# A change to a kernel

A Trainium2 kernel in raw Bass. Each change is traced through the code before it is run; then its result is given, and at the end why.

## The inputs

From the reference program:

~~~python
kernel_name = 'mk_hybrid_d1_jaxref_r8_591ad9'
~~~

The reference program's inputs, by name, type and shape:

~~~text
L0_attn_a_hidden_states: float32 [8, 512, 128]
L0_attn_a_ln_weight: float32 [128]
L0_attn_a_ln_bias: float32 [128]
L0_attn_a_k_weight: float32 [512, 128]
L0_attn_a_q_weight: float32 [512, 128]
L0_attn_a_bias: float32 [128]
L0_attn_b_w_qkv: float32 [384, 128]
L0_attn_b_w_out: float32 [128, 128]
L0_ffn_gate_w: float32 [128, 8]
L0_ffn_gate_b: float32 [8]
L0_ffn_w1: float32 [8, 128, 512]
L0_ffn_b1: float32 [8, 512]
L0_ffn_w2: float32 [8, 512, 128]
L0_ffn_b2: float32 [8, 128]
L0_ffn_ws1: float32 [128, 512]
L0_ffn_bs1: float32 [512]
L0_ffn_ws2: float32 [512, 128]
L0_ffn_bs2: float32 [128]
~~~

## The kernel

This version passes the check below. Parts that the changes do not touch are left out, as marked.

~~~python
from contextlib import ExitStack
import numpy as np
import concourse.bass as bass
from concourse import mybir
ALU = mybir.AluOpType
ACT = mybir.ActivationFunctionType
F32 = mybir.dt.float32
F16 = mybir.dt.float16
BF16 = mybir.dt.bfloat16
U32 = mybir.dt.uint32
I32 = mybir.dt.int32
AX = mybir.AxisListType
RMAX = bass.bass_isa.ReduceOp.max
P = 128
LN_EPS = 1e-5
HEADS, HEAD_DIM = 16, 8
E = 8
TPG = 4
# ... lines 19 to 25 stand in the diff
def wait(engine, semaphore, value):
    if isinstance(value, int) and value <= 0:
        return
    engine.wait_ge(semaphore, value)
def settle(engine, passed):
    engine.sem_inc(passed, 1)
def steps(engine, count, unroll, parts, table=None):
    most = max(lag for lag, _ in parts)
    first = unroll * (1 + -(-max(0, most - 1) // unroll)) if unroll > 2 else 2 * -(-(most + 1) // 2)
    loops = max(0, (count - first) // unroll)
    def straight(s):
        for lag, part in parts:
            u = s - lag
            if 0 <= u < count:
                part(u, u // unroll, u % unroll, *(table(u, 1) if table else ()))
    if loops < 2:
        for s in range(count + most):
            straight(s)
        return
    for s in range(first):
        straight(s)
    with engine.Fori(0, loops) as i:
        if table:
            known = table(i * unroll + (first - most), unroll + most)
        for k in range(unroll):
            for lag, part in parts:
                c = (k - lag) % unroll
                h = i + (first + k - lag - c) // unroll
                part(h * unroll + c, h, c, *([known[k - lag + most]] if table else ()))
    for s in range(first + loops * unroll, count + most):
        straight(s)
def build(nc, x_in, ln_w, ln_b, k_w, q_w, a_bias, w_qkv, w_out, gate_w, gate_b,
          w1, b1, w2, b2, ws1, bs1, ws2, bs2, out):
    B, S, D = x_in.shape
    NG = B * S // GT
    NT = NG * TPG
    TOK = NT * P
    assert D == P and S == GT
    REGION = TOK + RU
    UNITS = (2 * TOK + E * (RU - 1)) // RU
    UNITS = -(-UNITS // 4) * 4
    SPARE = UNITS - 2 * TOK // RU
# ... lines 68 to 74 stand in the diff
        def sb(name, shape, dt=F32):
            return ctx.enter_context(nc.sbuf_tensor(name, shape, dt))
        def sem(name):
            return ctx.enter_context(nc.semaphore(name))
        X = sb("X", [P, NT, D])
        big = sb("big", [P, NA * 1024])
        w1_stage = big[:, 0:WE]
        w2_stage = big[:, WE:2 * WE]
# ... lines 83 to 92 left out
        W1H, W1L = sb("W1H", [P, WE], F16), sb("W1L", [P, WE], F16)
        W2H, W2L = sb("W2H", [P, WE], F16), sb("W2L", [P, WE], F16)
        KW, KT, QW = sb("KW", [P, HB, D]), sb("KT", [P, HB * P]), sb("QW", [P, HB, D])
        WQKV, WQKVT = sb("WQKV", [P, 3, D]), sb("WQKVT", [P, 3 * D])
        WO, WOT = sb("WO", [P, D]), sb("WOT", [P, D])
        GWT, GB = sb("GWT", [P, E]), sb("GB", [P, E])
        GS = sb("GS", [P, 2, E], F16)
# ... lines 100 to 104 left out
        identh = sb("identh", [P, P], F16)
        onesb, before = sb("onesb", [P, P], BF16), sb("before", [P, P], BF16)
# ... lines 107 to 109 left out
        unit_no = sb("unit_no", [P, UNITS])
        iota_i = sb("iota_i", [P, UNITS], I32)
        dest = sb("dest", [P, NT, 2], I32)
        halfneg, quarter, tiny = sb("halfneg", [P, 1]), sb("quarter", [P, 1]), sb("tiny", [P, 1])
        amax, amaxr = sb("amax", [P, 4]), sb("amaxr", [P, 4])
# ... lines 115 to 120 stand in the diff
        RS, VA, VB, EST = (sb(n, [P, NT]) for n in ("RS", "VA", "VB", "EST"))
        PB = sb("PB", [P, 2, HB, GT])
        quarters = PB[:].rearrange("p r b t -> p (r b t)")
        XN = quarters[:, 0:2 * GT].rearrange("p (r t d) -> p r t d", r=2, t=TPG)
# ... lines 125 to 133 left out
        XHL = carve([2 * TPG * ROW]).bitcast(F16).rearrange("p (r t c n) -> p r t c n", r=2, t=TPG, c=2)
        HF = SC
        pad_rows = carve([PADS * RS_TILES * ROW // 2]).bitcast(F16).rearrange("p (e r n) -> p e r n",
# ... lines 137 to 141 left out
        CBS, CT = carve([2, TPG, E + 1]), carve([2, TPG, P])[0:E + 1]
        SLQ = sb("SLQ", [P, 2, TPG, 2], U32)
        GW = sb("GW", [P, NT, 2])
        CB = sb("CB", [P, NT, E + 1])
        DD, TH = sb("DD", [P, NT]), sb("TH", [P, NT])
        IXF, SLF = sb("IXF", [P, NT, 2]), sb("SLF", [P, NT, 2])
# ... lines 148 to 153 left out
        URI = sb("URI", [P, UNITS], I32)
        UW, UB = sb("UW", [P, UNITS], I32), sb("UB", [P, UNITS], I32)
        routing_at = carved[0]
        LG, MX = carve([NT, E]), carve([NT, 8])
        IX = carve([NT, 8]).bitcast(U32)
        OH, CB2, EX, PLACE = carve([2, NT, E]), carve([2, NT, E]), carve([E, NT]), carve([NT, E])
        SLT = CB2
        assert carved[0] <= NA * 1024, carved[0]
        carved[0] = routing_at
        XG = carve([4 * ROW]).bitcast(F16).rearrange("p (u r n) -> p u r n", u=4, r=RS_TILES)
# ... lines 164 to 169 stand in the diff
        QF, KF = carve([2, GT]), carve([2, TPG, D])
        QP, KP = carve([2, GT]), carve([2, TPG, D])
        QM, KM = YSQ, RN
        VF = carve([2, TPG, D + 1])
# ... lines 174 to 176 left out
        OT = carve([2, GT])
        assert carved[0] <= NA * 1024, carved[0]
        PA = [ctx.enter_context(nc.psum_tensor(f"PA{i}", [P, 1024], F32)) for i in range(2)]
        PBk = [ctx.enter_context(nc.psum_tensor(f"PB{i}", [P, 512], F32)) for i in range(2)]
        PC = [ctx.enter_context(nc.psum_tensor(f"PC{i}", [P, 512], F32)) for i in range(2)]
        a_read = [sem(f"a_read{i}") for i in range(2)]
        b_read = [sem(f"b_read{i}") for i in range(2)]
        c_read = [sem(f"c_read{i}") for i in range(2)]
# ... lines 185 to 190 left out
        for layer in range(2):
            if layer:
                USES.append(("linear", (3 * per, 3 * per), (2 * per, 2 * per), (2 * per, 2 * per)))
            USES += [(f"gate{layer}", (0, 0), (per, per), (per, per)),
                     (f"route{layer}", (0, 0), (0, 0), (1, 1)),
                     (f"shared{layer}", (NA // 2, NA // 2), (per, per), (per, per)),
                     (f"routed{layer}", (half_units,) * 2, (half_units,) * 2, (half_units,) * 2)]
# ... lines 198 to 202 left out
                n += rings["ABC".index(ring)][slot]
            raise ValueError(part)
# ... lines 205 to 211 stand in the diff
            s_ready u_ready r_ready c_ready w_ready v_ready z_ready
            at_ready sq_ready p3_ready s6_ready p9_ready o_ready ss_ready rx_ready
            xh_ready xl_ready xt_ready gate_ready route_step pm_ready counts_ready places_ready
            gap_ready th_ready routed_out_ready rows_ready
# ... lines 216 to 222 stand in the diff
        s = {n: sem(n) for n in names}
        ROUTE_STEPS = 2 * NT + 13
# ... lines 225 to 229 left out
        scattered = [s[f"scattered{i}"] for i in range(2)]
# ... lines 231 to 243 left out
        def _(sp):
            sp.dma_start(X[:, 0:NT // 2, :], x_view[:, 0:NT // 2, :]).then_inc(s["x_loaded"], 16)
            sp.dma_start(X[:, NT // 2:NT, :], x_view[:, NT // 2:NT, :]).then_inc(s["x_loaded"], 16)
            sp.dma_start(KW[:], k_w.rearrange("(b p) d -> p b d", p=P)).then_inc(s["kw_loaded"], 16)
# ... lines 248 to 254 left out
            for dst, src in small:
                sp.dma_start(dst, src).then_inc(s["small_loaded"], 16)
            assert len(small) == 12
            sp.dma_start(w1_stage[:, 0:E * HB * P].rearrange("p (e n) -> p e n", e=E),
                         w1.rearrange("e d n -> d e n")).then_inc(s["w1_loaded"], 16)
            sp.dma_start(w1_stage[:, E * HB * P:WE], ws1).then_inc(s["w1_loaded"], 16)
            sp.dma_start(w2_stage[:, 0:E * HB * P].rearrange("p (e h d) -> p e h d", e=E, h=HB),
                         w2.rearrange("e (h p) d -> p e h d", p=P)).then_inc(s["w2_loaded"], 16)
            sp.dma_start(w2_stage[:, E * HB * P:WE].rearrange("p (h d) -> p h d", h=HB),
                         ws2.rearrange("(h p) d -> p h d", p=P)).then_inc(s["w2_loaded"], 16)
            for layer in range(2):
                sp.wait_ge(s["table_ready"], layer + 1)
                sp.wait_ge(s["pads_made"], 2)
# ... lines 268 to 288 stand in the diff
                    sp.wait_ge(result_stored[k], 16 * RS_TILES * (UNITS // 4) * (layer + 1))
                def load_results(g, h, k):
                    wait(sp, s["x_moe"], layer * NG + g - 1)
                    sp.dma_start(YG[:, k, :].rearrange("p (t c) -> p t c", t=TPG),
                                 results_view[:, bass.ds(g * TPG, TPG), :]).then_inc(yg_loaded[k], 16)
                steps(sp, NG, 2, [(0, load_results)])
            def store(g, h, k):
                sp.wait_ge(s["x_moe"], NG + 1 + g)
                sp.dma_start(out_view[:, bass.ds(g * TPG, TPG), :],
                             X[:, bass.ds(g * TPG, TPG), :]).then_inc(s["stored"], 16)
            steps(sp, NG, 2, [(0, store)])
            sp.wait_ge(s["stored"], 16 * NG)
        @block.gpsimd
        def _(pool):
            made = [0]
            def const(ins):
                made[0] += 1
                ins.then_inc(s["consts_made"], 1)
# ... lines 307 to 332 left out
            const(pool.iota(iota_i[:], pattern=[[1, UNITS]], base=0, channel_multiplier=0))
            const(pool.tensor_copy(unit_no[:], iota_i[:]))
            const(pool.iota(dest[:], pattern=[[2 * P, NT], [1, 2]], base=0, channel_multiplier=2))
# ... lines 336 to 338 left out
                return pool.tensor_tensor(out=dst, in0=src, in1=halfneg[:].to_broadcast([P, n]), op=ALU.pow)
            pool.wait_ge(s["k_squares"], HB)
# ... lines 341 to 347 stand in the diff
                pool.tensor_tensor(out=X[:, bass.ds(g * TPG, TPG), :], in0=X[:, bass.ds(g * TPG, TPG), :],
                                   in1=ABIAS[:].unsqueeze(1).to_broadcast([P, TPG, D]),
                                   op=ALU.add).then_inc(s["bias_added"], 1)
            pool.wait_ge(s["small_loaded"], 16 * 12)
            steps(pool, NG, 2, [(0, add_bias)])
            def square(n, h, k):
# ... lines 354 to 360 stand in the diff
                pool.tensor_tensor(out=SC[:, k, :], in0=RR[:, k, :], in1=RR[:, k, :],
                                   op=ALU.mult).then_inc(s["s6_ready"], 1)
            def x_scale(n, h, k):
# ... lines 364 to 367 left out
                wait(pool, c_read[slot], used("C", "value", slot) + h)
# ... lines 369 to 372 left out
                power(RX[:, slot, :], RX[:, slot, :], TPG).then_inc(s["rx_ready"], 1)
            steps(pool, NA, 4, [(1, sixth), (4, x_scale)])
# ... lines 375 to 381 stand in the diff
                if layer:
                    pool.wait_ge(s["x_moe"], 1)
                    pool.memset(VF[:, :, :, D:D + 1], 1.0).then_inc(s["ones_made"], 1)
                def scatter(n, h, k):
# ... lines 386 to 398 stand in the diff
                    pool.wait_ge(c_read[k % 2], read("C", f"routed{layer}", k % 2, 2 * h + k // 2))
                    pool.wait_ge(s["dst_ready"], n + 1)
                    settle(pool, s["pool_passed"])
                    for r in range(RS_TILES):
                        pool.indirect_dma_start(
                            results, bass.IndirectOffsetOnAxis(ap=DST[:, k, r:r + 1], axis=0),
                            YT[:, k, r, :], None).then_inc(result_stored[k], 16)
                steps(pool, UNITS, 4, [(0, store_results)])
        @block.scalar
        def _(act):
# ... lines 409 to 415 left out
            def query_affine(g, h, k):
# ... lines 417 to 421 left out
                act.activation(QT[:, bass.ds(g * GT, GT)], PBk[k][:], ACT.Identity, scale=LNW[:],
                               bias=LNB[:]).then_inc(b_read[k], 1)
            def query_norm(g, h, k):
                act.wait_ge(s["norm_a"], g + 1)
                wait(act, s["qt_a"], g - 1)
                act.activation(RN[:, k, :], PC[k][:], ACT.Abs_reciprocal_sqrt,
                               bias=tiny[:]).then_inc(c_read[k], 1)
            act.wait_ge(s["consts_made"], CONSTS)
            root(1)
            root(2)
# ... lines 432 to 440 stand in the diff
                wait(act, s["z_ready"], n - 3)
                settle(act, s["act_passed"])
                act.activation(RR[:, k, :], u, ACT.Abs_reciprocal_sqrt, scale=-1.0,
                               bias=1.0).then_inc(s["r_ready"], 1)
            def half_angle(n, h, k):
                act.wait_ge(s["c_ready"], n + 1)
                act.activation(RR[:, k, :], RR[:, k, :], ACT.Square, scale=-1.0,
# ... lines 448 to 474 left out
            for layer in range(2):
                if layer:
                    root(roots(2))
                    def lin_exp(g, h, k):
# ... lines 479 to 489 left out
                        act.activation(VF[:, k, :, 0:D], kv[:, :, D:2 * D], ACT.Copy).then_inc(a_read[k], 1)
                    def lin_turn_out(g, h, k):
                        act.wait_ge(s["l_ot"], g + 1)
                        wait(act, s["l_fin"], g - 1)
                        act.activation(OT[:, k, :], PA[k][:, 0:GT], ACT.Copy).then_inc(a_read[k], 1)
                    def lin_turn_x(g, h, k):
                        act.wait_ge(s["l_xt"], g + 1)
                        wait(act, s["l_kv_ready"], g - 1)
                        act.activation(XTF[:, k, :], PBk[k][:], ACT.Copy).then_inc(b_read[k], 1)
                    steps(act, NG, 2, [(1, lin_exp), (0, lin_turn_x), (2, lin_turn_out)])
                def hi_part(g, h, k):
# ... lines 501 to 503 left out
                    act.activation(XR[:, bass.ds(g * TPG, TPG), 0:D], XNG[:, k, :, :], ACT.Copy,
                                   scale=X_SCALE).then_inc(s["xh_ready"], 1)
                def turn(g, h, k):
                    n = layer * NG + g
                    act.wait_ge(s["xt_ready"], n + 1)
                    act.activation(XT[:, bass.ds(g, 1), :, :].rearrange("p a c t -> p (a c t)"),
                                   PBk[k][:].bitcast(F16), ACT.Copy).then_inc(b_read[k], 1)
# ... lines 511 to 517 stand in the diff
                steps(act, NG, 2, [(0, hi_part), (1, turn)])
                act.wait_ge(s["gap_ready"], layer + 1)
                act.activation(TH[:], DD[:], ACT.Tanh, scale=0.5).then_inc(s["th_ready"], 1)
                def gates_slot(n, h, k):
# ... lines 522 to 525 left out
                    act.activation(CBS[:, slot, :, :], CB[:, bass.ds(g * TPG, TPG), :],
                                   ACT.Copy).then_inc(s["cbs_ready"], 1)
                def turn_gates(n, h, k):
# ... lines 529 to 533 left out
                    act.activation(CT[:, slot, :, :].rearrange("p t c -> p (t c)"),
                                   PBk[slot][0:E + 1, :], ACT.Copy).then_inc(b_read[slot], 1)
                def shared_gelu(n, h, k):
# ... lines 537 to 539 left out
                    for b in range(2):
                        col = E * HB + 2 * (k % 2) + b
                        ins = act.activation(HF[:, k, b * GT:(b + 1) * GT], PA[k % 2][:, b * GT:(b + 1) * GT],
                                             ACT.Gelu, scale=INV1, bias=B1T[:, col:col + 1])
                    ins.then_inc(a_read[k % 2], 1)
                wait(act, s["hl_ready"], layer * NA)
                wait(act, s["rhl_ready"], layer * UNITS)
                act.wait_ge(s["routed_out_ready"], layer + 1)
                steps(act, NA, 4, [(0, shared_gelu), (1, turn_gates), (0, gates_slot)])
                def routed_gelu(u, h, k, b1_at):
                    m = layer * UNITS + u
                    act.wait_ge(s["rh_ready"], m + 1)
                    wait(act, s["rhl_ready"], m - 3)
                    settle(act, s["act_passed"])
                    for b in range(HB):
                        ins = act.activation(HF[:, k, b * RU:(b + 1) * RU], PA[k % 2][:, b * RU:(b + 1) * RU],
                                             ACT.Gelu, scale=INV1, bias=B1T[:, bass.ds(b1_at + b, 1)])
                    ins.then_inc(a_read[k % 2], 1)
                def routed_out(u, h, k, _):
# ... lines 559 to 567 stand in the diff
                      table_values(mybir.EngineType.Activation, UB, HB))
        @block.tensor
        def _(pe):
            pe.wait_ge(s["consts_made"], CONSTS)
            pe.wait_ge(s["k_normed"], HB)
            for b in range(HB):
                last = pe.transpose(PBk[0][:, b * P:(b + 1) * P], KW[:, b, :], ident[:])
            last.then_inc(s["setup_t"], 1)
# ... lines 576 to 580 left out
            pe.transpose(PC[0][:, 0:nb], B1R[:], ident[0:nb, 0:nb]).then_inc(s["setup_t"], 1)
            def query_turn(g, h, k):
                pe.wait_ge(s["xn_done"], TPG * (g + 1))
                wait(pe, b_read[k], used("B", "query", k) + h)
                for t in range(TPG):
                    last = pe.transpose(PBk[k][:, t * P:(t + 1) * P], XN[:, k, t, :], ident[:])
                last.then_inc(s["yt_a"], 1)
# ... lines 588 to 592 left out
            def score(n, h, k):
# ... lines 594 to 596 left out
                for b in range(2):
                    blk = 2 * (k % 2) + b
                    last = pe.matmul(PA[k % 2][:, b * GT:(b + 1) * GT], KT[:, blk * P:(blk + 1) * P],
# ... lines 600 to 603 left out
            def value(n, h, k):
# ... lines 605 to 609 left out
                for t in range(TPG):
                    for b in range(HB):
                        last = pe.matmul(PC[slot][:, t * D:(t + 1) * D], PB[:, slot, b, t * P:(t + 1) * P],
# ... lines 613 to 615 left out
            for layer in range(2):
                if layer:
                    part = "linear"
                    def lin_qkv(g, h, k):
# ... lines 620 to 623 left out
                        for t in range(TPG):
                            last = pe.matmul(PA[k][:, t * 2 * D:(t + 1) * 2 * D],
                                             XTF[:, k, t * P:(t + 1) * P], WQKVT[:, D:3 * D])
                        last.then_inc(s["l_kv_ready"], 1)
                    def lin_state(g, h, k):
# ... lines 629 to 631 left out
                        for t in range(TPG):
                            last = pe.matmul(PBk[k][:, 0:D + 1], KF[:, k, t, :], VF[:, k, t, :],
                                             start=(t == 0), stop=(t == TPG - 1))
                        last.then_inc(s["l_state"], 1)
                    def lin_out(g, h, k):
# ... lines 637 to 639 left out
                        for t in range(TPG):
                            last = pe.matmul(PA[k][:, t * 256:t * 256 + D + HEADS],
                                             QF[:, k, t * P:(t + 1) * P], KVM[:, k, :])
                        last.then_inc(s["l_out"], 1)
                    def lin_turn_out(g, h, k):
                        pe.wait_ge(a_read[k], read("A", part, k, 3 * h + 1))
                        for t in range(TPG):
                            last = pe.transpose(PA[k][:, t * P:(t + 1) * P], OB2[:, k, t, :], ident[:])
                        last.then_inc(s["l_ot"], 1)
                    def lin_turn_x(g, h, k):
                        pe.wait_ge(s["xn_done"], 2 * NT + TPG * (g + 1))
                        wait(pe, b_read[k], used("B", part, k) + 2 * h)
                        for t in range(TPG):
                            last = pe.transpose(PBk[k][:, t * P:(t + 1) * P], XN[:, k, t, :], ident[:])
                        last.then_inc(s["l_xt"], 1)
                    def lin_project(g, h, k):
                        pe.wait_ge(a_read[k], read("A", part, k, 3 * h + 2))
                        wait(pe, c_read[k], used("C", part, k) + 2 * h + 1)
                        for t in range(TPG):
                            last = pe.matmul(PC[k][:, t * D:(t + 1) * D], OT[:, k, t * P:(t + 1) * P], WOT[:])
# ... lines 660 to 664 left out
                def turn(g, h, k):
# ... lines 666 to 669 left out
                    for c in range(2):
                        for t in range(TPG):
                            o = c * GT + t * P
                            last = pe.transpose(t16[:, o:o + P],
# ... lines 674 to 676 left out
                def gate(g, h, k):
                    pe.wait_ge(b_read[k], read("B", gp, k, h))
                    wait(pe, c_read[k], used("C", gp, k) + h)
                    for t in range(TPG):
                        for i, (c, w) in enumerate(((0, 0), (0, 1), (1, 0), (1, 1))):
                            x = XT[:, bass.ds(g, 1), c, t * P:(t + 1) * P].rearrange("p a t -> p (a t)")
                            last = pe.matmul(PC[k][:, t * E:(t + 1) * E], x, GS[:, w, :],
# ... lines 684 to 695 left out
                def shared_up(n, h, k):
                    g, m = 2 * h + k // 2, layer * NA + n
                    wait(pe, a_read[k % 2], used("A", sp_, k % 2) + 2 * h + k // 2)
                    for b in range(2):
# ... lines 700 to 704 left out
                        last = pe.matmul(o, W1L[:, c:c + P], xh, start=False, stop=True)
                    last.then_inc(s["h1_ready"], 1)
                def gate_turn(n, h, k):
# ... lines 708 to 712 left out
                    for t in range(TPG):
                        last = pe.transpose(PBk[slot][0:E + 1, t * P:(t + 1) * P], CBS[:, slot, t, :], ident[:])
                    last.then_inc(s["cbt_ready"], 1)
                def shared_down(n, h, k):
# ... lines 717 to 720 left out
                    wait(pe, c_read[slot], used("C", sp_, slot) + h)
                    pe.wait_ge(b_read[slot], read("B", sp_, slot, h))
                    for t in range(TPG):
                        o = PC[slot][:, t * D:(t + 1) * D]
                        for b in range(HB):
                            c = (E * HB + b) * P
                            hh, hl = HH[:, slot, b, t * P:(t + 1) * P], HL[:, slot, b, t * P:(t + 1) * P]
                            pe.matmul(o, hh, W2H[:, c:c + P], start=(b == 0), stop=False)
                            pe.matmul(o, hh, W2L[:, c:c + P], start=False, stop=False)
# ... lines 730 to 736 stand in the diff
                def routed_turn(u, h, k, _):
                    pe.wait_ge(xg_loaded[k], 16 * (layer * (UNITS // 4) + h + 1))
                    wait(pe, b_read[k % 2], used("B", rp, k % 2) + 2 * h + k // 2)
                    t16 = PBk[k % 2][:, 0:RU].bitcast(F16)
                    for c in range(2):
                        for r in range(RS_TILES):
                            o = c * RU + r * P
                            last = pe.transpose(t16[:, o:o + P], XG[:, k, r, c * P:(c + 1) * P], identh[:])
                    last.then_inc(s["tr_ready"], 1)
                def routed_up(u, h, k, w_at):
# ... lines 747 to 749 left out
                    for b in range(HB):
# ... lines 751 to 754 left out
                        last = pe.matmul(o, W1L[:, at], xh, start=False, stop=True)
                    last.then_inc(s["rh_ready"], 1)
                def routed_down(u, h, k, w_at):
# ... lines 758 to 760 left out
                    for r in range(RS_TILES):
                        o = PC[k % 2][:, r * D:(r + 1) * D]
                        for b in range(HB):
# ... lines 764 to 768 left out
                            last = pe.matmul(o, hh, W2L[:, at], start=False, stop=(b == HB - 1))
# ... lines 770 to 774 left out
        def _(dve):
            xg = lambda g: bass.ds(g * TPG, TPG)
# ... lines 777 to 820 left out
            def normalise_a(g, h, k):
# ... lines 822 to 824 left out
            def query(g, h, k):
                dve.wait_ge(c_read[k], read("C", "query", k, h))
# ... lines 827 to 839 left out
            dve.tensor_copy(B1T[:], PC[0][:, 0:(E + 1) * HB]).then_inc(c_read[0], 1)
            dve.wait_ge(s["x_loaded"], 32)
# ... lines 842 to 854 stand in the diff
            dve.tensor_reduce(amax[:, 3:4], B1T[:], AX.X, ALU.max,
                              apply_absolute_value=True).then_inc(s["amax_made"], 1)
            dve.wait_ge(s["amax_reduced"], 1)
            made = [0]
            def scale(ins):
                made[0] += 1
                ins.then_inc(s["scales_made"], 1)
                dve.wait_ge(s["scales_made"], made[0])
# ... lines 863 to 867 left out
            scale(dve.tensor_scalar(scl[:, 0:3], scl[:, 0:3], 2.0 ** 14, None, ALU.mult))
            scale(dve.tensor_scalar(SH, SH, 2.0 ** 15, None, ALU.mult))
            scale(dve.tensor_scalar(INV1, scl[:, 8:9], 2.0 ** -14 / X_SCALE, None, ALU.mult))
            scale(dve.tensor_scalar(INVG, scl[:, 10:11], 2.0 ** -14 / X_SCALE, None, ALU.mult))
            scale(dve.scalar_tensor_tensor(INV2, scl[:, 9:10], 2.0 ** -29, bound, ALU.mult, ALU.mult))
            scale(dve.tensor_tensor(SB, S2, SH, ALU.mult))
            assert made[0] == SCALE_STEPS
            dve.tensor_scalar(B2A[:], B2A[:], SB[0:E + 1], None, ALU.mult).then_inc(s["bias_scaled"], 1)
            dve.tensor_scalar(GS[:, 0, :], GWT[:], SG, None, ALU.mult).then_inc(s["gate_split"], 1)
# ... lines 877 to 889 stand in the diff
                dve.tensor_scalar(SC[:, k, :], PA[k % 2][:], 1.0 - 1e-6, -1.0 + 1e-6, ALU.min,
                                  ALU.max).then_inc(a_read[k % 2], 1)
            def cosine(n, h, k):
                dve.wait_ge(s["r_ready"], n + 1)
                dve.scalar_tensor_tensor(RR[:, k, :], big[:, bass.ds(n * 1024, 1024)], 1.0, RR[:, k, :], ALU.subtract,
                                         ALU.mult).then_inc(s["c_ready"], 1)
            def tangent(n, h, k):
                dve.wait_ge(s["v_ready"], n + 1)
                dve.tensor_tensor(big[:, bass.ds(n * 1024, 1024)], SC[:, k, :], RR[:, k, :],
# ... lines 899 to 910 left out
            def add_values(n, h, k):
# ... lines 912 to 916 left out
                for t in range(TPG):
                    row = X[:, bass.ds(g * TPG + t, 1), :].rearrange("p a d -> p (a d)")
                    last = dve.scalar_tensor_tensor(row, PC[slot][:, t * D:(t + 1) * D],
# ... lines 920 to 926 left out
            for layer in range(2):
# ... lines 928 to 993 left out
                def routing():
# ... lines 995 to 1023 left out
                    dve.tensor_tensor(PADF[:], EX[:, :, NT - 1], tiles[:, :, NT - 1],
                                      ALU.add).then_inc(c_read[0], 1)
                    dve.wait_ge(s["places_ready"], layer + 1)
                    dve.tensor_tensor(PLACE, PC[1][:, 0:NT * E].rearrange("p (t e) -> p t e", t=NT),
                                      EX.rearrange("p e t -> p t e"), ALU.add).then_inc(c_read[1], 1)
                    for k in range(2):
                        dve.wait_ge(c_read[k], read("C", rt, k, 0))
                    step(*[dve.tensor_tensor(SLT[:, c, :, :], PLACE, OH[:, c, :, :], ALU.mult)
                           for c in range(2)])
                    for c in range(2):
                        ins = dve.tensor_reduce(SLF[:, :, c], SLT[:, c, :, :], AX.X, ALU.add)
                        if c == 0:
                            step(ins)
                    ins.then_inc(s["routed_out_ready"], 1)
# ... lines 1038 to 1040 left out
                def rows(n, h, k):
                    if k % 2:
                        return
                    g, slot = 2 * h + k // 2, k // 2
                    wait(dve, scattered[slot], 16 * 2 * TPG * (layer * per + h))
# ... lines 1046 to 1053 stand in the diff
                    dve.wait_ge(a_read[k % 2], read("A", sp_, k % 2, 2 * h + k // 2))
                    g = 2 * h + k // 2
                    wait(dve, s["y_ready"], layer * NG + g - 1)
                    b = slice(2 * (k % 2), 2 * (k % 2) + 2)
# ... lines 1058 to 1060 left out
                    dve.scalar_tensor_tensor(HL[:, slot, b, :], hf, SH, HH[:, slot, b, :], ALU.mult,
                                             ALU.subtract).then_inc(s["hl_ready"], 1)
                def shared_add(n, h, k):
# ... lines 1064 to 1067 left out
                    dve.scalar_tensor_tensor(X[:, xg(g), :], PC[slot][:].rearrange("p (t d) -> p t d", t=TPG),
                                             INV2, X[:, xg(g), :], ALU.mult, ALU.add).then_inc(c_read[slot], 1)
                def table():
                    n = [layer * TABLE_STEPS]
                    def step(ins):
                        n[0] += 1
                        ins.then_inc(s["table_step"], 1)
# ... lines 1075 to 1104 left out
                wait(dve, s["rhl_ready"], layer * UNITS)
                table()
                steps(dve, NA, 4, [(3, shared_add), (0, later_rows), (0, shared_split)])
                def routed_copy(u, h, k):
                    m = layer * UNITS + u
                    dve.wait_ge(s["tr_ready"], m + 1)
                    wait(dve, s["rh_ready"], m - 1)
                    dve.tensor_copy(XT2[:, k % 2, :, :].rearrange("p c t -> p (c t)"),
                                    PBk[k % 2][:, 0:RU].bitcast(F16)).then_inc(b_read[k % 2], 1)
                def routed_dest(u, h, k):
# ... lines 1115 to 1121 stand in the diff
                    wait(dve, s["ro_ready"], m - 1)
                    dve.tensor_scalar(HHF[:, k % 2, 0:HB * RU], HF[:, k, 0:HB * RU], SH, None,
                                      ALU.mult).then_inc(s["rhh_ready"], 1)
                    dve.wait_ge(s["rhh_ready"], m + 1)
                    dve.scalar_tensor_tensor(HLF[:, k % 2, 0:HB * RU], HF[:, k, 0:HB * RU], SH, HHF[:, k % 2, 0:HB * RU],
                                             ALU.mult, ALU.subtract).then_inc(s["rhl_ready"], 1)
                steps(dve, UNITS, 4, [(0, routed_copy), (2, routed_split), (2, routed_dest)])
                def combine(g, h, k):
# ... lines 1130 to 1145 stand in the diff
                    def bn_combined(g, h, k):
                        dve.wait_ge(s["x_moe"], g + 1)
                        settle(dve, s["dve_passed"])
                        bn(2, g)
                    steps(dve, NG, 2, [(0, combine), (1, bn_combined)])
# ... lines 1151 to 1170 left out
~~~

## The check

Each version is built for the chip and then run in the instruction-level simulator with its race detector on. The run must end, and the outputs must be finite and agree with the reference within bounds. A version can fail by a data race, a semaphore race, a deadlock, NaN or inf, wrong values, a read of memory that it has not written, or a refusal by the build. The simulator fills memory that was never written with NaN and refuses most reads of bytes that still belong to an earlier tile.

## Change 1, to the kernel above

~~~diff
--- before.py
+++ after.py
@@ -19,7 +19,8 @@
 GT = TPG * P
 HB = 4
 X_SCALE = 1024.0
-ROW = 2 * P + 2
+ROW = 2 * P + 4
+AT_DEST, AT_GATE = 2 * P, 2 * P + 2
 QUARTER_PI = float(np.pi / 4)
 RS_TILES = 2
 RU = RS_TILES * P
@@ -68,7 +69,7 @@
     PADS = E + SPARE
     NA = 2 * NG
     WE = (E + 1) * HB * P
-    routed = nc.dram_tensor("routed_rows", [E * REGION + SPARE * RU, ROW], F16).ap()
+    routed = nc.dram_tensor("routed_rows", [E * REGION + SPARE * RU, ROW // 2], I32).ap()
     results = nc.dram_tensor("expert_results", [2 * TOK + PADS * RU, D], F32).ap()
     ctx = ExitStack()
     with ctx:
@@ -115,6 +116,7 @@
         scl = sb("scl", [P, 12])
         S1, S2, SG, SH = (scl[:, i:i + 1] for i in range(4))
         INV1, INV2, INVG, SB = (scl[:, i:i + 1] for i in range(4, 8))
+        peaks = sb("peaks", [P, 2, NG])
         kss, krs = sb("kss", [P, HB]), sb("krs", [P, HB])
         BN = sb("BN", [P, NT, 6])
         MEAN, VAR = sb("MEAN", [P, NT]), sb("VAR", [P, NT])
@@ -164,6 +166,7 @@
         XT2 = carve([2 * RU]).bitcast(F16).rearrange("p (u c t) -> p u c t", u=2, c=2)
         YT = carve([4, RS_TILES, D])
         DST = sb("DST", [P, 4, RS_TILES], U32)
+        GI = sb("GI", [P, 4, RS_TILES])
         YG = RR[:, 0:2, :]
         assert carved[0] <= NA * 1024, carved[0]
         carved[0] = parts_at
@@ -205,7 +208,7 @@
         def read(ring, part, slot, n):
             return used(ring, part, slot) + n + 1
         names = """x_loaded kw_loaded small_loaded w1_loaded w2_loaded consts_made
-            scales_made amax_made amax_reduced gate_split bias_scaled w_hi w_split
+            scales_made peak_made amax_made amax_reduced gate_split bias_scaled w_hi w_split
             k_squares k_prepared k_rs k_normed setup_t wot_copied pool_passed act_passed dve_passed
             bn_done stat_step var_ready root_ready xn_done
             yt_a ysq_a norm_a qt_a bias_added
@@ -216,7 +219,7 @@
             cbs_ready cbt_ready scattered0 scattered1 h1_ready hh_ready hl_ready y_ready
             table_step table_ready pads_made pads_stored
             xg_loaded0 xg_loaded1 xg_loaded2 xg_loaded3 tr_ready rh_ready rhh_ready
-            rhl_ready ro_ready dst_ready result_stored0 result_stored1 result_stored2
+            rhl_ready ro_ready dst_ready gate_scaled result_stored0 result_stored1 result_stored2
             result_stored3 yg_loaded0 yg_loaded1 x_moe1 x_moe
             l_xt l_q_ready l_kv_ready l_qe l_ke l_qf l_kf l_vf
             l_state l_kvm l_out l_nrm l_rnr l_ot l_fin ones_made stored""".split()
@@ -268,21 +271,22 @@
                 for e in range(E):
                     row = sp.value_load(PADI[0:1, e:e + 1], min_val=0, max_val=E * REGION - RU)
                     sp.dma_start(routed[bass.ds(row, RU), :].rearrange("(r p) n -> p r n", p=P),
-                                 pad_rows[:, e, :, :]).then_inc(s["pads_stored"], 16)
+                                 pad_rows[:, e, :, :].bitcast(I32)).then_inc(s["pads_stored"], 16)
                 if layer == 0:
                     for t in range(SPARE):
                         r0 = E * REGION + t * RU
                         sp.dma_start(routed[r0:r0 + RU, :].rearrange("(r p) n -> p r n", p=P),
-                                     pad_rows[:, E + t, :, :]).then_inc(s["pads_stored"], 16)
+                                     pad_rows[:, E + t, :, :].bitcast(I32)).then_inc(s["pads_stored"], 16)
                 sp.wait_ge(s["pads_stored"], 16 * (E * (layer + 1) + SPARE))
                 for k in range(2):
                     sp.wait_ge(scattered[k], 16 * NT * (layer + 1))
                 def load_rows(u, h, k):
                     wait(sp, s["tr_ready"], layer * UNITS + u - 3)
                     wait(sp, s["dst_ready"], layer * UNITS + u - 3)
+                    wait(sp, s["gate_scaled"], layer * UNITS + u - 3)
                     row = sp.value_load(URI[0:1, bass.ds(u, 1)], min_val=0,
                                         max_val=E * REGION + (SPARE - 1) * RU)
-                    sp.dma_start(XG[:, k, :, :],
+                    sp.dma_start(XG[:, k, :, :].bitcast(I32),
                                  routed[bass.ds(row, RU), :].rearrange("(r p) n -> p r n", p=P)).then_inc(xg_loaded[k], 16)
                 steps(sp, UNITS, 4, [(0, load_rows)])
                 for k in range(4):
@@ -341,7 +345,7 @@
             pool.tensor_scalar(kss[:], kss[:], 1e-24, None, ALU.max).then_inc(s["k_prepared"], 1)
             pool.wait_ge(s["k_prepared"], 1)
             power(krs[:], kss[:], HB).then_inc(s["k_rs"], 1)
-            pool.wait_ge(s["amax_made"], 4)
+            pool.wait_ge(s["amax_made"], 3)
             pool.partition_all_reduce(amaxr[:], amax[:], P, RMAX).then_inc(s["amax_reduced"], 1)
             def add_bias(g, h, k):
                 pool.wait_ge(s["xn_done"], TPG * (g + 1))
@@ -354,7 +358,7 @@
                 pool.wait_ge(a_read[k % 2], read("A", "score", k % 2, 2 * h + k // 2))
                 pool.tensor_tensor(out=big[:, bass.ds(n * 1024, 1024)], in0=SC[:, k, :], in1=SC[:, k, :],
                                    op=ALU.mult).then_inc(s["u_ready"], 1)
-            pool.wait_ge(s["w_split"], 2)
+            pool.wait_ge(s["w_split"], 4)
             steps(pool, NA, 4, [(0, square)])
             def sixth(n, h, k):
                 pool.wait_ge(s["p3_ready"], n + 1)
@@ -375,7 +379,7 @@
             pool.wait_ge(s["at_ready"], NA)
             pool.memset(pad_rows[:], 0.0).then_inc(s["pads_made"], 1)
             pool.wait_ge(s["pads_made"], 1)
-            pool.iota(pad_rows[:, :, :, 2 * P:ROW].bitcast(I32),
+            pool.iota(pad_rows[:, :, :, AT_DEST:AT_GATE].bitcast(I32),
                       pattern=[[RU, PADS], [P, RS_TILES], [0, 1]], base=2 * TOK,
                       channel_multiplier=1).then_inc(s["pads_made"], 1)
             for layer in range(2):
@@ -386,13 +390,13 @@
                     if k % 2:
                         return
                     slot = k // 2
-                    pool.wait_ge(s["rows_ready"], 3 * (layer * NG + 2 * h + k // 2 + 1))
+                    pool.wait_ge(s["rows_ready"], 4 * (layer * NG + 2 * h + k // 2 + 1))
                     settle(pool, s["pool_passed"])
                     for t in range(TPG):
                         for c in range(2):
                             pool.indirect_dma_start(
                                 routed, bass.IndirectOffsetOnAxis(ap=SLQ[:, slot, t, c:c + 1], axis=0),
-                                XHL[:, slot, t, c, :], None).then_inc(scattered[slot], 16)
+                                XHL[:, slot, t, c, :].bitcast(I32), None).then_inc(scattered[slot], 16)
                 steps(pool, NA, 4, [(0, scatter)])
                 def store_results(u, h, k):
                     n = layer * UNITS + u
@@ -432,9 +436,11 @@
             steps(act, NG, 2, [(1, query_norm), (0, query_affine)])
             act.wait_ge(s["scales_made"], SCALE_STEPS)
             act.wait_ge(s["w1_loaded"], 32)
-            act.activation(W1H[:], w1_stage, ACT.Copy, scale=S1).then_inc(s["w_hi"], 1)
             act.wait_ge(s["w2_loaded"], 32)
-            act.activation(W2H[:], w2_stage, ACT.Copy, scale=S2).then_inc(s["w_hi"], 1)
+            for hi, stage, scale_ in ((W1H, w1_stage, S1), (W2H, w2_stage, S2)):
+                for c in range(2):
+                    part_ = slice(c * WE // 2, (c + 1) * WE // 2)
+                    act.activation(hi[:, part_], stage[:, part_], ACT.Copy, scale=scale_).then_inc(s["w_hi"], 1)
             def inverse_cosine(n, h, k):
                 act.wait_ge(s["u_ready"], n + 1)
                 u = big[:, bass.ds(n * 1024, 1024)]
@@ -511,7 +517,7 @@
                 root(roots(1 + 2 * layer))
                 wait(act, s["h1_ready"], layer * NA)
                 wait(act, s["xl_ready"], layer * NG)
-                wait(act, s["rows_ready"], layer * 3 * NG)
+                wait(act, s["rows_ready"], layer * 4 * NG)
                 if layer == 0:
                     act.wait_ge(s["s_ready"], NA)
                     act.wait_ge(s["o_ready"], NG)
@@ -559,9 +565,12 @@
                     m = layer * UNITS + u
                     act.wait_ge(s["ro_ready"], m + 1)
                     wait(act, result_stored[k], 16 * RS_TILES * (layer * (UNITS // 4) + h))
+                    act.wait_ge(s["gate_scaled"], m + 1)
                     settle(act, s["act_passed"])
-                    act.activation(YT[:, k, :, :].rearrange("p r d -> p (r d)"), PC[k % 2][:, 0:RS_TILES * D],
-                                   ACT.Copy, scale=INV2).then_inc(c_read[k % 2], 1)
+                    for r in range(RS_TILES):
+                        last = act.activation(YT[:, k, r, :], PC[k % 2][:, r * D:(r + 1) * D],
+                                              ACT.Copy, scale=GI[:, k, r:r + 1])
+                    last.then_inc(c_read[k % 2], 1)
                 act.wait_ge(s["table_ready"], layer + 1)
                 act.wait_ge(s["hl_ready"], (layer + 1) * NA)
                 steps(act, UNITS, 4, [(3, routed_out), (0, routed_gelu)],
@@ -730,7 +739,7 @@
                             pe.matmul(o, hl, W2H[:, c:c + P], start=False, stop=False)
                         last = pe.matmul(o, CT[:, slot, t, :], B2A[:], start=False, stop=True)
                     last.then_inc(s["y_ready"], 1)
-                pe.wait_ge(s["w_split"], 2)
+                pe.wait_ge(s["w_split"], 4)
                 pe.wait_ge(s["bias_scaled"], 1)
                 steps(pe, NA, 4, [(0, shared_up), (1, gate_turn), (2, shared_down)])
                 rp = f"routed{layer}"
@@ -842,13 +851,16 @@
             dve.wait_ge(s["consts_made"], CONSTS)
             steps(dve, NG, 2, [(0, lambda g, h, k: bn(0, g))])
             statistics(0)
-            steps(dve, NG, 2, [(2, query), (0, normalise_a)])
+            def largest_weights(g, h, k):
+                n = WE // NG
+                for i, stage in ((0, w1_stage), (1, w2_stage)):
+                    dve.tensor_reduce(peaks[:, i, bass.ds(g, 1)], stage[:, bass.ds(g * n, n)], AX.X, ALU.max,
+                                      apply_absolute_value=True).then_inc(s["peak_made"], 1)
             dve.wait_ge(s["w1_loaded"], 32)
             dve.wait_ge(s["w2_loaded"], 32)
-            dve.tensor_reduce(amax[:, 0:1], w1_stage, AX.X, ALU.max,
-                              apply_absolute_value=True).then_inc(s["amax_made"], 1)
-            dve.tensor_reduce(amax[:, 1:2], w2_stage, AX.X, ALU.max,
-                              apply_absolute_value=True).then_inc(s["amax_made"], 1)
+            steps(dve, NG, 2, [(0, normalise_a), (2, query), (0, largest_weights)])
+            dve.wait_ge(s["peak_made"], 2 * NG)
+            dve.tensor_reduce(amax[:, 0:2], peaks[:], AX.X, ALU.max).then_inc(s["amax_made"], 1)
             dve.tensor_reduce(amax[:, 2:3], GWT[:], AX.X, ALU.max,
                               apply_absolute_value=True).then_inc(s["amax_made"], 1)
             dve.wait_ge(c_read[0], 1)
@@ -877,13 +889,13 @@
             dve.wait_ge(s["gate_split"], 1)
             dve.scalar_tensor_tensor(GS[:, 1, :], GWT[:], SG, GS[:, 0, :], ALU.mult,
                                      ALU.subtract).then_inc(s["gate_split"], 1)
-            dve.wait_ge(s["w_hi"], 1)
-            dve.scalar_tensor_tensor(W1L[:], w1_stage, S1, W1H[:], ALU.mult,
-                                     ALU.subtract).then_inc(s["w_split"], 1)
-            dve.wait_ge(s["w_hi"], 2)
-            dve.scalar_tensor_tensor(W2L[:], w2_stage, S2, W2H[:], ALU.mult,
-                                     ALU.subtract).then_inc(s["w_split"], 1)
-            dve.wait_ge(s["w_split"], 2)
+            n = 0
+            for lo, hi, stage, scale_ in ((W1L, W1H, w1_stage, S1), (W2L, W2H, w2_stage, S2)):
+                for c in range(2):
+                    part_, n = slice(c * WE // 2, (c + 1) * WE // 2), n + 1
+                    dve.wait_ge(s["w_hi"], n)
+                    dve.scalar_tensor_tensor(lo[:, part_], stage[:, part_], scale_, hi[:, part_], ALU.mult,
+                                             ALU.subtract).then_inc(s["w_split"], 1)
             def clip(n, h, k):
                 dve.wait_ge(s["s_ready"], n + 1)
                 wait(dve, s["z_ready"], n - 3)
@@ -1046,8 +1058,10 @@
                     settle(dve, s["dve_passed"])
                     dve.tensor_copy(XHL[:, slot, :, :, 0:2 * P], XR[:, xg(g), :].unsqueeze(2).to_broadcast(
                         [P, TPG, 2, 2 * P])).then_inc(s["rows_ready"], 1)
-                    dve.tensor_copy(XHL[:, slot, :, :, 2 * P:ROW].bitcast(I32),
+                    dve.tensor_copy(XHL[:, slot, :, :, AT_DEST:AT_GATE].bitcast(I32),
                                     dest[:, xg(g), :].unsqueeze(3)).then_inc(s["rows_ready"], 1)
+                    dve.tensor_copy(XHL[:, slot, :, :, AT_GATE:ROW].bitcast(F32),
+                                    GW[:, xg(g), :].unsqueeze(3)).then_inc(s["rows_ready"], 1)
                     dve.tensor_copy(SLQ[:, slot, :, :], SLF[:, xg(g), :]).then_inc(s["rows_ready"], 1)
                 def shared_split(n, h, k):
                     m, slot = layer * NA + n, k // 2
@@ -1115,7 +1129,9 @@
                     m = layer * UNITS + u
                     dve.wait_ge(xg_loaded[k], 16 * (layer * (UNITS // 4) + h + 1))
                     wait(dve, result_stored[k], 16 * RS_TILES * (layer * (UNITS // 4) + h))
-                    dve.tensor_copy(DST[:, k, :], XG[:, k, :, 2 * P:ROW].bitcast(U32).rearrange("p r n -> p (r n)")).then_inc(s["dst_ready"], 1)
+                    dve.tensor_copy(DST[:, k, :], XG[:, k, :, AT_DEST:AT_GATE].bitcast(U32).rearrange("p r n -> p (r n)")).then_inc(s["dst_ready"], 1)
+                    dve.tensor_scalar(GI[:, k, :], XG[:, k, :, AT_GATE:ROW].bitcast(F32).rearrange("p r n -> p (r n)"),
+                                      INV2, None, ALU.mult).then_inc(s["gate_scaled"], 1)
                 def routed_split(u, h, k):
                     m = layer * UNITS + u
                     dve.wait_ge(a_read[k % 2], read("A", rp, k % 2, 2 * h + k // 2))
@@ -1130,16 +1146,11 @@
                     n = layer * NG + g
                     dve.wait_ge(yg_loaded[k], 16 * (layer * NG // 2 + h + 1))
                     dve.wait_ge(c_read[k], read("C", sp_, k, h))
-                    for t in range(TPG):
-                        row = X[:, bass.ds(g * TPG + t, 1), :].rearrange("p a d -> p (a d)")
-                        for c in range(2):
-                            gate = GW[:, bass.ds(g * TPG + t, 1), c]
-                            y = YG[:, k, (2 * t + c) * D:(2 * t + c + 1) * D]
-                            ins = dve.scalar_tensor_tensor(row, y, gate, row, ALU.mult, ALU.add)
-                            if c == 0:
-                                ins.then_inc(s["x_moe1"], 1)
-                                dve.wait_ge(s["x_moe1"], TPG * n + t + 1)
-                    ins.then_inc(s["x_moe"], 1)
+                    x = X[:, xg(g), :]
+                    y = YG[:, k, :].rearrange("p (t c d) -> p t c d", t=TPG, c=2)
+                    dve.tensor_tensor(x, y[:, :, 0, :], x, ALU.add).then_inc(s["x_moe1"], 1)
+                    dve.wait_ge(s["x_moe1"], n + 1)
+                    dve.tensor_tensor(x, y[:, :, 1, :], x, ALU.add).then_inc(s["x_moe"], 1)
                 if layer:
                     steps(dve, NG, 2, [(0, combine)])
                 else:
~~~

### Trace

1. Hunks in order.
   - ROW goes from 258 to 260 fp16, with AT_DEST=256 and AT_GATE=258.
   - `routed` becomes [.., 130] I32.
   - New `peaks` [P,2,NG] and `GI` [P,4,2]. New semaphores `peak_made` and `gate_scaled`.
   - SP bitcasts the pad stores and the XG load, and gains a `gate_scaled` wait.
   - Pool waits become `amax_made` 3, `w_split` 4 and `rows_ready` 4 per group. Its iota slice is renamed and its scatter is bitcast.
   - ACT splits W1H/W2H into halves. Its `rows_ready` wait uses 4*NG. `routed_out` becomes two activations scaled by GI.
   - PE waits `w_split` 4.
   - DVE gains chunked weight maxima inside the query loop, a split in four halves (one wait removed), a fourth copy in `rows`, GI in `routed_dest`, and a `combine` made of two adds.

2. Row layout. The XHL carve is 2*4*260=2080 fp32, or 4160 fp16, which is 2*4*2*260. The XG carve is 4*260=1040 fp32, or 2080 fp16, which is 4*2*260. `pad_rows` uses ROW//2=130 per row. Row pitch is 520 bytes, the destination is at byte 512 and the gate at byte 516, all multiples of 4, as the Trainium skill's SBUF page asks of 4-byte operands. `XG[:, k, :, :].bitcast(I32)` is [128,2,130], and the DRAM side "(r p) n -> p r n" gives [128,2,130]. The scatter source is [128,130] against rows of 130. Shapes agree.

3. Is every byte of a row written? In XHL: 0:256 from XR, 256:258 from `dest`, 258:260 from GW. In pads: `memset(pad_rows[:], 0.0)` covers all 260, then iota rewrites 256:258 with the same [PADS,2,1] shape. Pad gates are 0.0, so pad results are finite zeros going to pad destinations. No unwritten bytes.

4. Is GW ready when `rows` reads it? Its write is in omitted lines. The old `combine` read it under the same name, and CB, the gates sent to PE in the shared part, must come from the same tanh. `SLT = CB2` is overwritten near the end of `routing`, after the CB2 scratch is spent. The printed lines give no sign of a later write. Index order matches: XHL's (t,c), `dest[:, xg(g), :]` and `GW[:, xg(g), :]` are all [P,4,2].

5. `rows_ready`. DVE now increments four times per group (XR copy, dest, gate, SLQ). Pool waits 4*(layer*NG+g+1): first 4, then 8, with layer 1 starting at 4*NG+4. ACT waits 4*NG in layer 1 before rewriting XR. The fourth increment is SLQ's, so all four are complete. The slot is guarded before all writes by `scattered[slot]`. Consistent.

6. GI. DVE writes slot k for u after xg_loaded[k] and after result_stored[k] reaches 32*(layer*UNITS/4+h), meaning unit u-4 is stored. Pool stored it after the `c_read` that the second ACT activation raised. So both ACT reads of GI[:, k] for u-4 are over. The first activation has no increment, but ScalarE is strict FIFO, and the increment comes from the last one. ACT waits `gate_scaled` m+1 before reading. Closed both ways.

7. XG reuse. SP for u waits `tr_ready`, `dst_ready` and `gate_scaled` at u-3, meaning u-4 is finished. For u=4 this is 1: unit 0 is done. The new read is covered by the new wait.

8. Does ACT's new wait make a cycle? ACT at step u+3 runs `routed_out(u)`, then gelu(u+3). DVE raises `gate_scaled` for u at its step u+2, after copy(u+2) and split(u). Split(u) needs gelu(u), issued at ACT step u. Copy(u+2) needs turn(u+2), whose XG load needs `gate_scaled` count u-1, unit u-2. dest(u) needs result_stored for u-4, fed by `routed_out(u-4)` at ACT step u-1. Every item is earlier in ACT's stream than step u+3. For u=0: dest(0) at DVE step 2 needs loads 0..2, gelu(0) and no store. No cycle in printed lines.

9. Weights maxima. Both load waits now precede the loop, and SP's printed loads wait for nothing from DVE. 2*WE=9216 must fit in NA*1024; with NG=8, n=576 and chunks 0..7 cover 4608. The loop has most=2 and first=4, loops=2: trips 0-3, then 4-7, then drain. `peak_made` ends at 16 and DVE waits 16 before reducing [P,2,8] into amax[:, 0:2]. amax increments are 1+1+1=3, and Pool waits 3. Absolute values were taken in the chunks.

10. Order inside that loop is now normalise_a(s) before query(s-2). Could normalise_a(s) need query(s-2)? Its XN slot reuse is freed by PE's transpose of s-2. That needs ACT affine(s-4), which follows norm(s-5), which waits `qt_a` s-6, and query(s-3) is already done. The `query` body is partly omitted, but the printed waits leave slack.

11. Split. ACT raises `w_hi` 1..4 in the order W1 a, W1 b, W2 a, W2 b. DVE waits 1..4 in the same order, with halves of 2304. Removed: DVE's own `wait w_split 2`. What did it protect? `big` holding the stages. The first writer of `big` is Pool `square`, behind `w_split` 4. DVE's `tangent` write waits `v_ready`, itself downstream of `u_ready`. `clip` writes SC, which cannot lie in `big`, since `square` and `tangent` use all NA*1024 columns in this loop. PE waits 4 before reading W1L and W2L. Closed.

12. `combine`. `x_moe1` rises once per group and the wait is n+1: 1 at the first, NG at the end of layer 0, NG+1 next. y is [P,4,2,128] of the 1024 columns. The second add waits for the first, so the RAW hazard that the skill's VectorE page warns of is met. The gate is already in YT: GI=gate*INV2, algebraically the old product. The expert bias goes through CT and B2A and is untouched.

13. Legality and space. ACT takes a [P,1] fp32 scale; DVE takes INV2 as pointer scalar. SBUF growth is 64+32 bytes outside `big`, and the carve grows by 16+32 floats or so (PADS=16); totals cannot be formed from the printed lines.

14. Weighing. No fault was met. The riskiest new access is ACT's GI read and its reuse, closed by `act.wait_ge(s["gate_scaled"], m + 1)` and the `result_stored[k]` wait in `routed_dest`. The residue is the omitted GW write and any omitted wait on `rows_ready`. The forecast is a pass.

Verdict before the run: it passes the check (chance of passing: 87 in 100).

### Result

The version passed the check.

## Why change 1 passed

A near version produced NaN or inf:

~~~text
NonfiniteError: big has 3 nan elements, 0.009014423076923078%
~~~

From that version to this one:

~~~diff
--- before.py
+++ after.py
@@ -70,5 +70,5 @@
     NA = 2 * NG
     WE = (E + 1) * HB * P
-    routed = nc.dram_tensor("routed_rows", [E * REGION + SPARE * RU, ROW], F16).ap()
+    routed = nc.dram_tensor("routed_rows", [E * REGION + SPARE * RU, ROW // 2], I32).ap()
     results = nc.dram_tensor("expert_results", [2 * TOK + PADS * RU, D], F32).ap()
     ctx = ExitStack()
@@ -272,10 +272,10 @@
                     row = sp.value_load(PADI[0:1, e:e + 1], min_val=0, max_val=E * REGION - RU)
                     sp.dma_start(routed[bass.ds(row, RU), :].rearrange("(r p) n -> p r n", p=P),
-                                 pad_rows[:, e, :, :]).then_inc(s["pads_stored"], 16)
+                                 pad_rows[:, e, :, :].bitcast(I32)).then_inc(s["pads_stored"], 16)
                 if layer == 0:
                     for t in range(SPARE):
                         r0 = E * REGION + t * RU
                         sp.dma_start(routed[r0:r0 + RU, :].rearrange("(r p) n -> p r n", p=P),
-                                     pad_rows[:, E + t, :, :]).then_inc(s["pads_stored"], 16)
+                                     pad_rows[:, E + t, :, :].bitcast(I32)).then_inc(s["pads_stored"], 16)
                 sp.wait_ge(s["pads_stored"], 16 * (E * (layer + 1) + SPARE))
                 for k in range(2):
@@ -287,5 +287,5 @@
                     row = sp.value_load(URI[0:1, bass.ds(u, 1)], min_val=0,
                                         max_val=E * REGION + (SPARE - 1) * RU)
-                    sp.dma_start(XG[:, k, :, :],
+                    sp.dma_start(XG[:, k, :, :].bitcast(I32),
                                  routed[bass.ds(row, RU), :].rearrange("(r p) n -> p r n", p=P)).then_inc(xg_loaded[k], 16)
                 steps(sp, UNITS, 4, [(0, load_rows)])
@@ -397,5 +397,5 @@
                             pool.indirect_dma_start(
                                 routed, bass.IndirectOffsetOnAxis(ap=SLQ[:, slot, t, c:c + 1], axis=0),
-                                XHL[:, slot, t, c, :], None).then_inc(scattered[slot], 16)
+                                XHL[:, slot, t, c, :].bitcast(I32), None).then_inc(scattered[slot], 16)
                 steps(pool, NA, 4, [(0, scatter)])
                 def store_results(u, h, k):
~~~

The riskiest point is the type under which the packed row moves. A row now carries an fp32 gate, written through `XHL[:, slot, :, :, AT_GATE:ROW].bitcast(F32)`. Read as fp16, its upper half is finite for a gate between 0 and 1 (at most 0x3F80). Its lower half is arbitrary mantissa bits, and about one pattern in 32 has all five fp16 exponent bits set, nearly always a NaN.

The near version scattered `XHL[:, slot, t, c, :]` as F16. Its message names `big`, where the row buffers are carved, and 3 NaN at 0.0090144% means 33280 elements, which is 128 × 260: exactly one scatter source. With 128 gates, about 4 such halves are expected. The XG load has twice as many elements.

The rule comes from the message: the simulator judges the elements a DMA reads by the dtype of the view through which it reads them. `XHL[:, slot, t, c, :].bitcast(I32)` with `routed` declared `ROW // 2], I32` moves the same 520 bytes as integers. `XG[:, k, :, :].bitcast(I32)` does so on the way back.

Before the change only `dest` was packed there. Its integers stay below 0x7C00, so both halves were finite as fp16.

No printed skill page gives a finiteness check on the chip. An F16 to F16 DMA is no cast, so the near version would likely deliver the same bytes (not run).

The trace in hindsight. The forecast was right. Steps 6 and 7 close the real ordering risks with GI and XG. Step 2 recounts the row correctly (260 fp16, 130 I32, 520 bytes) but treats the bitcasts only as matching shapes; it never asks what the gate's bits are when read as fp16, so the near version's fault was not weighed. Step 4 rests on the omitted GW write, step 10 on the partly omitted `query`, and step 11's placement of SC on an omitted declaration. The pass settles for the simulator that GW was written before `rows` and that no omitted wait used the old `rows_ready` count in a harmful way.

To carry over. When fp32 values are packed into rows of a 16-bit float buffer, check the dtype of the view through which each DMA reads the row: this simulator reports bit patterns that are NaN in that type, and moving the row as I32 avoids it.
